# A change to a kernel

A Trainium2 kernel in raw Bass. Each change is traced through the code before it is run; then its result is given, and at the end why.

## The inputs

From the reference program:

~~~python
kernel_name = 'mk_gps_d1_gnn_r8_4f7cbd'
~~~

The reference program's inputs, by name, type and shape:

~~~text
x: float32 [6250, 256]
src: int32 [100000]
dst: int32 [100000]
edge_type_16: int32 [100000]
edge_weight1: float32 [100000, 1]
L0_gnn_weight: float32 [16, 256, 256]
L0_mix_Wqkv: float32 [256, 768]
L0_mix_Wproj: float32 [256, 256]
L0_mix_bproj: float32 [256]
L0_mix_ln_g: float32 [256]
L0_mix_ln_b: float32 [256]
L0_mix_Wg1: float32 [256, 64]
L0_mix_bg1: float32 [64]
L0_mix_Wg2: float32 [64, 256]
L0_mix_bg2: float32 [256]
L0_ffn_router_w: float32 [8, 256]
L0_ffn_w1: float32 [8, 256, 256]
L0_ffn_b1: float32 [8, 256]
L0_ffn_w2: float32 [8, 256, 256]
L0_ffn_b2: float32 [8, 256]
~~~

## The kernel

This version passes the check below. Parts that the changes do not touch are left out, as marked.

~~~python
from contextlib import ExitStack
import concourse.bass as bass
from concourse import mybir
ALU = mybir.AluOpType
ACT = mybir.ActivationFunctionType
AX = mybir.AxisListType
F32 = mybir.dt.float32
F32R = mybir.dt.float32r
I32 = mybir.dt.int32
U32 = mybir.dt.uint32
P = 128
EPS = 1e-5
HI, LO = 0, 1
PASSES = ((HI, HI), (LO, HI), (HI, LO))
class Tally:
    def __init__(self, sem):
        self.sem, self.n = sem, 0
    def inc(self, instruction):
        instruction.then_inc(self.sem, 1)
        self.n = self.n + 1
    def link(self, eng, instruction):
        self.inc(instruction)
        eng.wait_ge(self.sem, self.n)
def gps_layer(nc, x, src, dst, rel, norm, Wr, Wqkv, Wproj, bproj, ln_g, ln_b, Wg1, bg1, Wg2, bg2,
              router_w, w1, b1, w2, b2, out):
    N, C = x.shape
    E = src.shape[0]
    R = Wr.shape[0]
    X = router_w.shape[0]
    G = Wg1.shape[1]
    NT = -(-N // P)
    TAIL = N - (NT - 1) * P
    NP = NT // 2
    CC = C // P
# ... lines 35 to 38 left out
    WIN = P
    STEP = 32
    SHIFT = 2
    ET = NT * EPT
    ER = 112
    EB = ET // ER
    PAD_DST = -100000
    VW = P + 1
    KVW = C + CC * VW
    WC = 4
    AHEAD = 2 * X
# ... lines 50 to 60 left out
    with ctx:
        def sb(name, shape, dt, where=ctx):
            return where.enter_context(nc.sbuf_tensor(name, shape, dt))
        def sem(name):
            return ctx.enter_context(nc.semaphore(name))
        xres = sb("xres", [P, NT, C], F32)
# ... lines 67 to 74 left out
        ident = sb("ident", [P, P], F32)
# ... lines 76 to 82 left out
        b2s = sb("b2s", [X, C], F32)
        iota8 = sb("iota8", [P, X], F32)
        small = sb("small", [P, 160], F32)
        smallu = sb("smallu", [P, 2, X], U32)
# ... lines 87 to 112 left out
        tt = sb("tt", [P, 2, CC, 2 * P], F32R, two)
        xtp = sb("xtp", [P, 2, 2 * C], F32R, two)
        hgp = sb("hgp", [G, 2, P], F32, two)
        ht = [sb(f"ht{b}", [P, 2, CC, 2 * P], F32R, two) for b in range(2)]
        idxcur = sb("idxcur", [P, 2 * EPT], I32, two)
        bank = [ctx.enter_context(nc.psum_tensor(f"bank{b}", [P, 512], F32)) for b in range(8)]
# ... lines 119 to 125 left out
        stage = stg[:].rearrange("p (h j) c -> p h (j c)", h=2)
        slot = raw[:].rearrange("p a b -> p (a b)")[:, 0:SLOTS * KVW].rearrange(
            "p (s w) -> p s w", s=SLOTS)
        rs = raw[:].rearrange("p a b -> p (a b)")
        gate = rs[:, 0:512]
        ogf = rs[:, 512:1024]
        tn = rs[:, 1024:1536].rearrange("p (a c) -> p a c", a=2)
        acc = rs[:, 1536:2048].rearrange("p (a c) -> p a c", a=2)
        hf = [rs[:, 2048 + 512 * b:2560 + 512 * b] for b in range(2)]
        comb = rs[:, 3072:3072 + 2 * X].rearrange("p (a e) -> p a e", a=2)
        lg = rs[:, 3088:3088 + 2 * X].rearrange("p (a e) -> p a e", a=2)
        top = rs[:, 3104:3104 + 2 * X].rearrange("p (a e) -> p a e", a=2)
        idf = rs[:, 3120:3120 + 2 * X].rearrange("p (a e) -> p a e", a=2)
        cb2 = rs[:, 3136:3136 + 2 * X].rearrange("p (a e) -> p a e", a=2)
        ct = rs[0:X, 3200:3456]
        f_dsl, f_low, f_turn, f_same = rs[:, 0:ET], rs[:, 800:928], rs[:, 928:1056], rs[:, 1056:1184]
        f_dup = rs[:, 1184:1185]
        f_i = rs[:, 1188:1191].bitcast(I32)
        og = xtp[:].rearrange("p a b -> p (a b)").rearrange("p (h c n) -> p h c n", h=2, c=CC)
        b1c = cols[:, 0:2 * X]
        gcol, bcol, bg2c = cols[:, 16:18], cols[:, 18:20], cols[:, 20:22]
        bg2h = small[:, 0:2]
        s2 = small[:, 2:4]
        stats = small[:, 4:16].rearrange("p (a b) -> p a b", a=2)
        mv = small[:, 16:20].rearrange("p (a b) -> p a b", a=2)
        rstd = small[:, 20:22]
# ... lines 152 to 154 left out
        dlt = small[:, 28:30]
        th = small[:, 30:32]
# ... lines 157 to 173 left out
        dve_chain = sem("dve_chain")
# ... lines 175 to 207 left out
        gath = [sem(f"gath{g}") for g in range(4)]
        msg_hi = sem("msg_hi")
        msg_lo = sem("msg_lo")
        sel_done = sem("sel_done")
# ... lines 212 to 220 stand in the diff
        h_lo = sem("h_lo")
        y_mm = sem("y_mm")
        y_add = sem("y_add")
        out_st = sem("out_st")
        acc_free = sem("acc_free")
        dsl_st = sem("dsl_st")
        far_idx, far_dst, far_turn, far_row, far_uniq, far_in, far_msg, far_mm, far_sum, far_st, far_ld, far_x, \
            far_init = (sem("far_" + n) for n in ("idx", "dst", "turn", "row", "uniq", "in", "msg", "mm", "sum", "st",
                                                  "ld", "x", "init"))
        k_shift_diag = sem("k_shift_diag")
# ... lines 231 to 237 stand in the diff
        def edge_window(q):
            first = (STEP * q - WIN // 2) % P
            return dbl[:, (P - first) % P:(P - first) % P + P]
        def window_parts(q):
            return {0: [(64, 128, -1), (0, 64, 0)], 1: [(96, 128, -1), (0, 96, 0)],
                    2: [(0, 128, 0)], 3: [(32, 64, 0), (64, 128, 0), (0, 32, 1)]}[q]
        def apart(eng):
            eng.sem_inc(waited[eng_names.index(eng.engine)], 1)
        def first_phase_over(eng):
            eng.wait_ge(gnn_mm, 8 * NT)
            eng.wait_ge(bias_in, NT)
            eng.wait_ge(kmax_up, NT)
            eng.wait_ge(hgt_cp, NT)
            eng.wait_ge(kv_cp, 2 * NT)
            for b, n in ((0, NP + 1), (1, NP)):
                eng.wait_ge(xt_st[b], 16 * n)
                eng.wait_ge(kv_st[b], 16 * n)
                eng.wait_ge(hg_st[b], 16 * n)
        ADDS = {0: 2, 1: 2, 2: 1, 3: 3}
        @block.sync
        def _(sp):
            sp.wait_ge(cleared, 1)
            for a, v in ((src_r, src), (rel_r, rel), (dst_r, dst), (norm_r, norm.rearrange("e a -> (e a)"))):
                a3 = a.rearrange("p (b e) -> p b e", b=EB)
                first = (ER - SHIFT) * P
                sp.dma_start(a3[SHIFT:ER, 0, :], v[0:first].rearrange("(p e) -> p e", e=P)).then_inc(edges_in, 16)
                mid = first + (EB - 2) * ER * P
                sp.dma_start(a3[:, 1:EB - 1, :], v[first:mid].rearrange("(b p e) -> p b e", p=ER, e=P)).then_inc(edges_in, 16)
# ... lines 266 to 272 left out
            sp.dma_start(vrow[0:2 * X, :], b1.rearrange("x (a e) -> (x a) e", a=CC)).then_inc(vec_in, 16)
            sp.dma_start(bg1r, bg1.rearrange("(a e) -> a e", a=1)).then_inc(vec_in, 16)
            sp.dma_start(rwr[:], router_w).then_inc(vec_in, 16)
            sp.dma_start(b2s[:], b2).then_inc(vec_in, 16)
# ... lines 277 to 282 left out
            def stores(k, i, b):
                sp.wait_ge(xt_lo, k + 1)
                sp.dma_start(xt_d[bass.ds(k, 1)].rearrange("a p f -> (a p) f"),
                             halves(xt[b][:].rearrange("p h c n -> p (h c n)"))).then_inc(xt_st[b], 16)
                sp.wait_ge(kv_cp, 2 * k + 2)
                sp.dma_start(kv_d[bass.ds(k, 1)].rearrange("a p f -> (a p) f"), kvs[b][:]).then_inc(kv_st[b], 16)
                for h in range(2):
# ... lines 290 to 293 left out
                    if h == 0:
                        sp.wait_ge(hgt_cp, k + 1)
                        sp.dma_start(hg_d[bass.ds(k, 1)].rearrange("a p f -> (a p) f"), hgt[b][:]).then_inc(hg_st[b], 16)
# ... lines 297 to 304 left out
            def load_slots(i):
                for s in range(SLOTS):
                    if not isinstance(i, int) or i > 0:
                        sp.wait_ge(ctx_mm, SLOTS * (i - 1) + s + 1)
                    sp.dma_start(slot[:, s, :], kv_d[bass.ds(SLOTS * i + s, 1)].rearrange("a p f -> (a p) f")
                                 ).then_inc(kv_in[s], 16)
            load_slots(0)
            with sp.Fori(1, NT // SLOTS) as i:
                load_slots(i)
# ... lines 314 to 320 stand in the diff
                sp.wait_ge(y_add, 2 * X * p + X * nt + AHEAD)
                if nt == 2:
                    sp.dma_start(out[0:NP * 2 * P].rearrange("(a p) c -> p a c", p=P)[:, bass.ds(2 * p, 2), :],
                                 acc).then_inc(out_st, 16)
                else:
                    sp.dma_start(out[(NT - 1) * P:N, :], acc[0:TAIL, 0, :]).then_inc(out_st, 16)
            load_pair(0, 2)
            sp.sem_inc(acc_free, 1)
            with sp.Fori(1, NP) as p:
                load_pair(p, 2)
                store_pair(p - 1, 2)
                sp.wait_ge(out_st, 16 * p)
                sp.sem_inc(acc_free, 1)
            load_pair(NP, 1)
            store_pair(NP - 1, 2)
            sp.wait_ge(out_st, 16 * NP)
            sp.sem_inc(acc_free, 1)
            store_pair(NP, 1)
            sp.wait_ge(out_st, 16 * (NP + 1))
        @block.gpsimd
        def _(pool):
            pool.memset(ident[:], 0.0).then_inc(consts, 1)
            pool.memset(ones[:], 1.0).then_inc(consts, 1)
            pool.wait_ge(consts, 2)
            pool.affine_select(out=ident[:], in_=ident[:], compare_op=ALU.not_equal, fill=1.0, base=0,
                               pattern=[[-1, P]], channel_multiplier=1).then_inc(consts, 1)
            pool.iota(smallu[:, 0, :].bitcast(I32), pattern=[[1, X]], base=0, channel_multiplier=0).then_inc(consts, 1)
            pool.iota(raw[:, 0, 0:2 * P].bitcast(I32), pattern=[[0, 2], [1, P]], base=0,
                      channel_multiplier=0).then_inc(consts, 1)
            pool.iota(lo_i, pattern=[[STEP, ET // SUP], [0, SUP]], base=-WIN // 2,
                      channel_multiplier=0).then_inc(consts, 1)
            pool.wait_ge(consts, 6)
            pool.tensor_copy(iota8[:], smallu[:, 0, :].bitcast(I32)).then_inc(consts, 1)
# ... lines 354 to 359 left out
            pc = Tally(pool_chain)
# ... lines 361 to 364 left out
            def load_tail():
                pool.dma_start(xres[0:TAIL, NT - 1, :], x[(NT - 1) * P:N, :]).then_inc(x_in, 16)
# ... lines 367 to 445 left out
            def gathers(i, groups):
                for s in range(groups):
                    if s % 4 == 0:
                        for g in range(4):
                            if not isinstance(i, int) or i > 0:
                                pool.wait_ge(gath[g], 64 * (2 * i - 1 + s // 4))
                        pool.tensor_copy(idxcur[:, s * SUP:(s + 4) * SUP],
                                         gidx[:, bass.ds((8 * i + s) * SUP, 4 * SUP)]).then_inc(idx_cur, 1)
                        pool.wait_ge(idx_cur, 2 * i + s // 4 + 1)
                    if s >= 4 or not isinstance(i, int) or i > 0:
                        pool.wait_ge(msg_lo, SUP * (8 * i + s - 3))
                        apart(pool)
                    for j in range(SUP):
                        pool.indirect_dma_start(
# ... lines 460 to 467 stand in the diff
                pc.link(pool, pool.tensor_scalar(ve[:, 0:nt], mv[:, 0:nt, 1], EPS, None, ALU.add))
# ... lines 469 to 479 stand in the diff
            chunks = [Wr[WC * n:WC * n + WC] for n in range(4)] + \
                     [w[WC * n:WC * n + WC] for w in (w1, w2) for n in range(2)]
            def load_chunk(n):
# ... lines 483 to 485 left out
            def split_hi(n):
                act.wait_ge(raw_in[n % 2], 32 * (n // 2 + 1))
                act.copy(wreg[:, HI, n % 4].rearrange("p c r o -> p (c r o)"), raw[:, n % 2, :]).then_inc(w_hi, 1)
            act.wait_ge(dve_chain, EDGE_PREP)
# ... lines 490 to 494 left out
            act.copy(nrm[:, 0:4 * ER], bank[4][:, 0:4 * ER]).then_inc(setup_act, 1)
            act.copy(nrm[:, 4 * ER:ET], bank[5][:, 0:ET - 4 * ER]).then_inc(setup_act, 1)
            act.wait_ge(mixw_in, 64)
            act.copy(wkvg[:, HI, :, 0:2 * C], wkv_raw[:]).then_inc(setup_act, 1)
            act.copy(wproj[:, HI], wp_raw[:]).then_inc(setup_act, 1)
            act.wait_ge(dve_chain, WG1_READY)
            act.copy(wkvg[:, HI, :, 2 * C:2 * C + G], wg1_f[:]).then_inc(setup_act, 1)
            act.wait_ge(setup_pe, 4)
            act.copy(wqt[:].rearrange("p c n -> p (c n)"), bank[6][:]).then_inc(setup_act, 1)
# ... lines 504 to 519 left out
            def tile_act(k, i, b, more, nxt):
# ... lines 521 to 536 left out
                act.copy(hgt[b][:], bank[7][0:G, 0:P]).then_inc(hgt_cp, 1)
# ... lines 538 to 557 left out
            with act.Fori(0, NT // SLOTS) as i:
                exps(i)
            act.wait_ge(setup_pe, 8)
            act.mul(wqc[:, HI].rearrange("p c n -> p (c n)"), bank[4][:], 0.5).then_inc(setup_act, 1)
            first_phase_over(act)
            def msgs(i, s, first):
                S = 8 * i + s
                act.wait_ge(gath[s % 4], 64 * (2 * i + s // 4 + 1))
                if s >= 2 or not first:
                    act.wait_ge(edge_mm, S - 1)
# ... lines 568 to 592 stand in the diff
                    act.wait_ge(y_add, 2 * X * p + AHEAD)
# ... lines 594 to 620 stand in the diff
            dve.sem_inc(y_add, AHEAD)
            dve.memset(src_r, 0)
            dve.memset(rel_r, 0)
# ... lines 624 to 626 left out
            dve.memset(xres[96:P, NT - 1, :], 0.0)
# ... lines 628 to 682 left out
            def layer_norm(k, i, b):
# ... lines 684 to 686 left out
                xk = xres[:, bass.ds(k, 1), :].rearrange("p a c -> p (a c)")
# ... lines 688 to 729 left out
            base = ch.n
# ... lines 731 to 739 left out
            for c in range(CC):
                ins = dve.tensor_scalar(dg[:, c * P:(c + 1) * P], ident[:], kcol[:, c:c + 1], None, ALU.mult)
# ... lines 742 to 763 left out
            dve.scalar_tensor_tensor(out=wqc[:, LO].rearrange("p c n -> p (c n)"), in0=bank[4][:], scalar=0.5,
                                     in1=halves(wqc[:, HI].rearrange("p c n -> p (c n)")), op0=ALU.mult,
                                     op1=ALU.subtract).then_inc(wqc_done, 1)
            dve.wait_ge(dve_chain, FLAG_READY)
            far = dve.value_load(flag[0:1, 0:1], min_val=0, max_val=NT * P * R)
            with dve.If(far > 0):
# ... lines 770 to 772 left out
                with dve.Fori(0, ET) as t:
# ... lines 774 to 777 left out
                    dve.tensor_scalar(f_turn, ones[:], dcol, None, ALU.mult).then_inc(far_turn, 1)
# ... lines 779 to 781 left out
                    fch.link(dve, dve.tensor_reduce(f_dup, f_turn, AX.X, ALU.add))
                    dve.scalar_tensor_tensor(out=f_i[:, 2:3], in0=f_dup, scalar=float(FAR), in1=dcol,
                                             op0=ALU.mult, op1=ALU.add).then_inc(far_uniq, 1)
                    dve.wait_ge(far_in, 32 * t + 32)
                    dve.tensor_scalar(stg[:, 3, :], stg[:, 0, :], nrm[:, bass.ds(t, 1)], None,
                                      ALU.mult).then_inc(far_msg, 1)
                    dve.wait_ge(far_mm, t + 1)
                    dve.wait_ge(far_uniq, t + 1)
                    dve.tensor_tensor(stg[:, 2, :], bank[7][:, 0:C], stg[:, 1, :], ALU.add).then_inc(far_sum, 1)
                with dve.Fori(0, NT) as k:
                    dve.wait_ge(far_ld, 16 * k + 16 * (NT + 2))
                    xk = xres[:, bass.ds(k, 1), :]
                    dve.tensor_tensor(xk, xk, stg[:, 3:4, :], ALU.add).then_inc(far_x, 1)
            with dve.Else():
                dve.sem_inc(dve_chain, 3 * ET)
            ch.n = ch.n + 3 * ET
            def adds_before(S8, s):
                return 16 * S8 + 8 * (s // 4) + sum(ADDS[q] for q in range(s % 4)) - SKIPPED
            def msgs(i, s, first):
                S = 8 * i + s
                if s >= 2 or not first:
                    dve.wait_ge(edge_mm, S - 1)
                for j in range(SUP):
                    dve.tensor_scalar(sel[:, (s % 2) * SUP + j, :], edge_window(s % 4), dpr[:, bass.ds(SUP * S + j, 1)],
                                      None, ALU.is_equal).then_inc(sel_done, 1)
                for j in range(SUP):
                    m = (s % 2) * SUP + j
                    dve.wait_ge(msg_hi, SUP * S + j + 1)
                    dve.scalar_tensor_tensor(out=ml[:, m, :], in0=stg[:, (s % 4) * SUP + j, :],
                                             scalar=nrm[:, bass.ds(SUP * S + j, 1)], in1=halves(mh[:, m, :]),
                                             op0=ALU.mult, op1=ALU.subtract).then_inc(msg_lo, 1)
            def adds(i, s):
                dve.wait_ge(edge_mm, 8 * i + s + 1)
                if not (isinstance(i, int) and i == 0 and s == 0):
                    dve.wait_ge(edge_add, adds_before(i, s))
                for a, b, t in window_parts(s % 4):
                    if isinstance(i, int) and not 0 <= 2 * i + s // 4 + t < NT:
                        continue
# ... lines 820 to 839 stand in the diff
                    ch.inc(dve.bn_stats(stats[:, a, :], xres[:, bass.ds(2 * p + a, 1), :].rearrange("p a c -> p (a c)")))
                dve.wait_ge(dve_chain, ch.n)
# ... lines 842 to 873 stand in the diff
                for a in range(nt):
# ... lines 875 to 922 stand in the diff
            for a, (rows, at, need) in enumerate(((erow[:, 0, :], 0, 1), (erow[:, 1, :], 2, 2), (norm_r, 4, 2))):
                pe.wait_ge(dve_chain, need)
                for j in range(EB):
                    mm = pe.transpose(bank[at + j // 4][:, (j % 4) * ER:(j % 4 + 1) * ER],
                                      rows[:, j * P:(j + 1) * P], ident[0:ER, 0:ER])
                mm.then_inc(setup_pe, 1)
            pe.wait_ge(mixw_in, 64)
            for c in range(CC):
                for d in range(CC):
                    mm = pe.transpose(bank[6][:, c * C + d * P:c * C + (d + 1) * P],
                                      wq_raw[:, d, c * P:(c + 1) * P], ident[:])
            mm.then_inc(setup_pe, 1)
            pe.wait_ge(vec_in, 8 * 16)
            pe.transpose(bank[7][:, 0:22], vrow[0:22, :], ident[0:22, 0:22])
            for c in range(CC):
                mm = pe.transpose(bank[7][:, 32 + c * X:32 + (c + 1) * X], rwr[:, c * P:(c + 1) * P], ident[0:X, 0:X])
            mm.then_inc(setup_pe, 1)
            pe.wait_ge(dve_chain, WG1_READY)
# ... lines 941 to 945 left out
            def three(dst, stat, mov, k0=0, chunks=CC):
                n = 0
                for c in range(chunks):
                    for a, b in PASSES:
                        mm = pe.matmul(dst, stat(a, c), mov(b, c), start=(n == 0), stop=(n == 3 * chunks - 1))
                        n += 1
                return mm
            def turn(k, b):
# ... lines 954 to 956 left out
                for c in range(CC):
                    mm = pe.transpose(bank[0][:, c * P:(c + 1) * P], xn[b][:, c * P:(c + 1) * P], ident[:])
# ... lines 959 to 990 left out
            pe.wait_ge(dve_chain, MIXW_READY)
# ... lines 992 to 999 left out
            for c in range(CC):
                mm = pe.transpose(bank[0][:, c * P:(c + 1) * P], kmax[:, c * P:(c + 1) * P], ident[:])
            mm.then_inc(setup_pe, 1)
            pe.wait_ge(k_shift_diag, 2)
            pe.matmul(bank[1][:, 0:C], ones[:], dg[:], start=True, stop=True).then_inc(kmb_mm, 1)
            def contexts(i, first, last):
                for s in range(SLOTS):
                    pe.wait_ge(k_exp, SLOTS * i + s + 1)
                    rows = TAIL if last and s == SLOTS - 1 else P
                    for c in range(CC):
                        mm = pe.matmul(bank[2 + c][:, 0:VW], slot[0:rows, s, c * P:(c + 1) * P],
                                       slot[0:rows, s, C + c * VW:C + (c + 1) * VW],
                                       start=(first and s == 0), stop=(last and s == SLOTS - 1))
                    mm.then_inc(ctx_mm, 1)
            contexts(0, True, False)
            with pe.Fori(1, NT // SLOTS - 1) as i:
                contexts(i, False, False)
            contexts(NT // SLOTS - 1, False, True)
            pe.wait_ge(ctx_done, CC * NB)
            for d in range(CC):
                for c in range(CC):
                    mm = pe.matmul(bank[4][:, d * C + c * P:d * C + (c + 1) * P], wqt[:, c, d * P:(d + 1) * P],
                                   ctxbd[:, c, :], start=True, stop=True)
            mm.then_inc(setup_pe, 1)
            def adds_before(S8, s):
                return 16 * S8 + 8 * (s // 4) + sum(ADDS[q] for q in range(s % 4)) - SKIPPED
            def edges(i, s, first):
                S = 8 * i + s
                if s >= 2 or not first:
                    pe.wait_ge(edge_add, adds_before(i, s - 1) if s >= 1 else adds_before(i - 1, 7))
                pe.wait_ge(sel_done, SUP * S + SUP)
                for j in range(SUP):
                    m = (s % 2) * SUP + j
                    pe.wait_ge(msg_lo, SUP * S + j + 1)
# ... lines 1034 to 1110 stand in the diff
                with pe.Fori(0, ET) as t:
                    pe.wait_ge(far_turn, t + 1)
                    pe.transpose(bank[6][:, 0:P], f_turn, ident[:]).then_inc(far_row, 1)
# ... lines 1114 to 1146 stand in the diff
def kernel(**inputs):
    import numpy as _np
    import concourse.bacc as _bacc
    from concourse import mybir as _mybir
# ... lines 1151 to 1161 left out
~~~

## The check

Each version is built for the chip and then run in the instruction-level simulator with its race detector on. The run must end, and the outputs must be finite and agree with the reference within bounds. A version can fail by a data race, a semaphore race, a deadlock, NaN or inf, wrong values, a read of memory that it has not written, or a refusal by the build. The simulator fills memory that was never written with NaN and refuses most reads of bytes that still belong to an earlier tile.

## Change 1, to the kernel above

~~~diff
--- before.py
+++ after.py
@@ -212,9 +212,11 @@
         edge_mm = sem("edge_mm")
         edge_add = sem("edge_add")
         xtp_in = sem("xtp_in")
-        mix_pe = sem("mix_pe")
-        mix_act = sem("mix_act")
-        mix_dve = sem("mix_dve")
+        out_mm, gate_mm, gate_act, og_dve, og_hi, og_lo, proj_mm, tn_dve, tt_mm, tt_hi, tt_lo, logit_mm, gap_dve, \
+            gap_act, comb_dve, acc_dve, ct_mm, ct_act, b2_mm, b2_add = (sem(n) for n in (
+                "out_mm", "gate_mm", "gate_act", "og_dve", "og_hi", "og_lo", "proj_mm", "tn_dve", "tt_mm", "tt_hi",
+                "tt_lo", "logit_mm", "gap_dve", "gap_act", "comb_dve", "acc_dve", "ct_mm", "ct_act", "b2_mm",
+                "b2_add"))
         h_mm = sem("h_mm")
         h_act = sem("h_act")
         h_hi = sem("h_hi")
@@ -231,7 +233,6 @@
         kmb_mm = sem("kmb_mm")
         ctx_done = sem("ctx_done")
         wqc_done = sem("wqc_done")
-        tt_lo = sem("tt_lo")
         block = ctx.enter_context(nc.Block())
         def halves(t):
             return t.bitcast(F32)
@@ -314,7 +315,7 @@
             first_phase_over(sp)
             def load_pair(p, nt):
                 if not isinstance(p, int) or p > 0:
-                    sp.wait_ge(mix_pe, 7 * p - 4)
+                    sp.wait_ge(proj_mm, p)
                 sp.dma_start(halves(xtp[:, 0:nt, :]), xt_d[bass.ds(2 * p, nt)].rearrange("a p f -> p a f")).then_inc(xtp_in, 16)
                 sp.dma_start(hgp[:, 0:nt, :], hg_d[bass.ds(2 * p, nt)].rearrange("a p f -> p a f")).then_inc(xtp_in, 16)
             def store_pair(p, nt):
@@ -460,8 +461,8 @@
                             stg[:, (s % 4) * SUP + j, :], None, table,
                             bass.IndirectOffsetOnAxis(ap=idxcur[:, s * SUP + j:s * SUP + j + 1], axis=0),
                             bounds_check=NT * P * R - 1, oob_is_err=False).then_inc(gath[s % 4], 16)
-                    if (i if isinstance(i, int) else 1) > 0 and s == min(6, groups - 1):
-                        roots2(i - 1, 2)
+                    if s == 0 and not (isinstance(i, int) and i < 2):
+                        roots2(i - 2, 2)
             def roots2(p, nt):
                 pool.wait_ge(var2_ready, 2 * p + nt)
                 apart(pool)
@@ -469,11 +470,13 @@
                 pool.tensor_tensor(rstd[:, 0:nt], ve[:, 0:nt], half[:, 0:nt], ALU.pow).then_inc(rstd2_ready, 1)
             gathers(0, 8)
             base = pc.n
-            with pool.Fori(1, NP) as i:
-                pc.n = base + i - 1
+            gathers(1, 8)
+            with pool.Fori(2, NP) as i:
+                pc.n = base + i - 2
                 gathers(i, 8)
-            pc.n = base + NP - 1
+            pc.n = base + NP - 2
             gathers(NP, 4)
+            roots2(NP - 1, 2)
             roots2(NP, 1)
         @block.scalar
         def _(act):
@@ -568,25 +571,25 @@
                 for j in range(SUP):
                     act.activation(mh[:, (s % 2) * SUP + j, :], stg[:, (s % 4) * SUP + j, :], ACT.Copy,
                                    scale=nrm[:, bass.ds(SUP * S + j, 1)]).then_inc(msg_hi, 1)
-            def mix(p, nt):
-                n = nt * P
-                act.wait_ge(mix_pe, 7 * p + 2)
+            def cols2(t, n):
+                return t.rearrange("p (c n) -> p c n", c=CC)[:, :, 0:n]
+            def GATE(p, nt):
+                act.wait_ge(gate_mm, p + 1)
                 for c in range(CC):
-                    act.activation(gate[:, c * 256:c * 256 + n], bank[5][:, c * 256:c * 256 + n], ACT.Tanh,
-                                   bias=bg2h[:, c:c + 1], scale=0.5).then_inc(mix_act, 1)
-                act.wait_ge(mix_dve, 5 * p + 1)
-                act.copy(og[:, HI, :, 0:n], ogf.rearrange("p (c n) -> p c n", c=CC)[:, :, 0:n]).then_inc(mix_act, 1)
-            def prep(p, nt):
-                n = nt * P
-                act.wait_ge(mix_pe, 7 * p + 4)
-                act.copy(tt[:, HI, :, 0:n], bank[5][:].rearrange("p (c n) -> p c n", c=CC)[:, :, 0:n]).then_inc(mix_act, 1)
-            def route(p, nt):
-                act.wait_ge(mix_dve, 5 * p + 4)
-                act.activation(th[:, 0:nt], dlt[:, 0:nt], ACT.Tanh, scale=0.5).then_inc(mix_act, 1)
-                act.wait_ge(mix_pe, 7 * p + 6)
-                act.copy(ct[:, 0:nt * P], bank[5][0:X, 0:nt * P]).then_inc(mix_act, 1)
-            def gelus(p, e, nt):
-                n = nt * P
+                    act.activation(gate[:, c * 256:c * 256 + nt * P], bank[5][:, c * 256:c * 256 + nt * P], ACT.Tanh,
+                                   bias=bg2h[:, c:c + 1], scale=0.5).then_inc(gate_act, 1)
+                act.wait_ge(og_dve, p + 1)
+                act.copy(og[:, HI, :, 0:nt * P], cols2(ogf, nt * P)).then_inc(og_hi, 1)
+            def TURN(p, nt):
+                act.wait_ge(tt_mm, p + 1)
+                act.copy(tt[:, HI, :, 0:nt * P], cols2(bank[5][:], nt * P)).then_inc(tt_hi, 1)
+            def LOGIT(p, nt):
+                act.wait_ge(gap_dve, p + 1)
+                act.activation(th[:, 0:nt], dlt[:, 0:nt], ACT.Tanh, scale=0.5).then_inc(gap_act, 1)
+            def COMBT(p, nt):
+                act.wait_ge(ct_mm, p + 1)
+                act.copy(ct[:, 0:nt * P], bank[6][0:X, 0:nt * P]).then_inc(ct_act, 1)
+            def LAYER1(p, nt, e):
                 T = X * p + e
                 act.wait_ge(h_mm, T + 1)
                 if e == 0:
@@ -594,27 +597,17 @@
                 if e >= 2:
                     act.wait_ge(h_lo, T - 1)
                 for c in range(CC):
-                    act.activation(hf[e % 2][:, c * 256:c * 256 + n], bank[2 + e % 2][:, c * 256:c * 256 + n],
+                    act.activation(hf[e % 2][:, c * 256:c * 256 + nt * P], bank[2 + e % 2][:, c * 256:c * 256 + nt * P],
                                    ACT.Gelu, bias=b1c[:, 2 * e + c:2 * e + c + 1]).then_inc(h_act, 1)
                 act.wait_ge(h_act, 2 * T + 2)
                 if e >= 2:
                     act.wait_ge(y_mm, T - 1)
-                act.copy(ht[e % 2][:, HI, :, 0:n],
-                         hf[e % 2].rearrange("p (c n) -> p c n", c=CC)[:, :, 0:n]).then_inc(h_hi, 1)
-            def body(i, groups, first):
-                for s in range(groups):
-                    msgs(i, s, first)
-                    if not first:
-                        interleaved(s, i - 1, 2, groups, mix, prep, route, gelus)
-            body(0, 8, True)
-            with act.Fori(1, NP) as i:
-                body(i, 8, False)
-            body(NP, 4, False)
-            mix(NP, 1)
-            prep(NP, 1)
-            route(NP, 1)
-            for e in range(X):
-                gelus(NP, e, 1)
+                act.copy(ht[e % 2][:, HI, :, 0:nt * P], cols2(hf[e % 2], nt * P)).then_inc(h_hi, 1)
+            def slot_of(i, s, groups, p1, n1, p2, n2):
+                if s < groups:
+                    msgs(i, s, isinstance(i, int) and i == 0)
+                in_slot(s, p1, n1, p2, n2, GATE=GATE, TURN=TURN, LOGIT=LOGIT, COMBT=COMBT, LAYER1=LAYER1)
+            run(act, slot_of, NP)
         @block.vector
         def _(dve):
             ch = Tally(dve_chain)
@@ -820,20 +813,21 @@
                     k = 2 * i + s // 4 + t
                     xk = xres[a:b, bass.ds(k, 1), :].rearrange("p a c -> p (a c)")
                     dve.tensor_tensor(xk, bank[s % 2][a:b, 0:C], xk, ALU.add).then_inc(edge_add, 1)
-            def mix(p, nt):
+            def cols2(t, n):
+                return t.rearrange("p (c n) -> p c n", c=CC)[:, :, 0:n]
+            def GATE(p, nt):
                 n = nt * P
-                dve.wait_ge(mix_act, 6 * p + 2)
-                dve.scalar_tensor_tensor(out=ogf.rearrange("p (c n) -> p c n", c=CC)[:, :, 0:n],
-                                         in0=gate.rearrange("p (c n) -> p c n", c=CC)[:, :, 0:n], scalar=1.0,
-                                         in1=bank[4][:].rearrange("p (c n) -> p c n", c=CC)[:, :, 0:n],
-                                         op0=ALU.add, op1=ALU.mult).then_inc(mix_dve, 1)
-                dve.wait_ge(mix_act, 6 * p + 3)
-                dve.tensor_tensor(og[:, LO, :, 0:n], ogf.rearrange("p (c n) -> p c n", c=CC)[:, :, 0:n],
-                                  halves(og[:, HI, :, 0:n]), ALU.subtract).then_inc(mix_dve, 1)
-            def prep(p, nt):
-                n = nt * P
+                dve.wait_ge(gate_act, 2 * p + 2)
+                dve.wait_ge(out_mm, p + 1)
+                dve.scalar_tensor_tensor(out=cols2(ogf, n), in0=cols2(gate, n), scalar=1.0,
+                                         in1=cols2(bank[4][:], n), op0=ALU.add, op1=ALU.mult).then_inc(og_dve, 1)
+            def GATE_LOW(p, nt):
+                dve.wait_ge(og_hi, p + 1)
+                dve.tensor_tensor(og[:, LO, :, 0:nt * P], cols2(ogf, nt * P),
+                                  halves(og[:, HI, :, 0:nt * P]), ALU.subtract).then_inc(og_lo, 1)
+            def STATS(p, nt):
                 xp = xres[:, bass.ds(2 * p, nt), :]
-                dve.wait_ge(mix_pe, 7 * p + 3)
+                dve.wait_ge(proj_mm, p + 1)
                 ch.link(dve, dve.tensor_tensor(xp, bank[4][:].rearrange("p (a c) -> p a c", a=2)[:, 0:nt], xp, ALU.add))
                 apart(dve)
                 for a in range(nt):
@@ -842,32 +836,30 @@
                 apart(dve)
                 for a in range(nt):
                     dve.bn_aggr(mv[:, a, :], stats[:, a, :]).then_inc(var2_ready, 1)
+            def NORM(p, nt):
                 dve.wait_ge(rstd2_ready, p + 1)
                 for a in range(nt):
-                    ins = dve.tensor_scalar(tn[:, a, :], xres[:, bass.ds(2 * p + a, 1), :].rearrange("p a c -> p (a c)"),
-                                            mv[:, a, 0:1], rstd[:, a:a + 1], ALU.subtract, ALU.mult)
-                    ch.inc(ins)
-                dve.wait_ge(dve_chain, ch.n)
-                dve.wait_ge(acc_free, p + 1)
-                dve.tensor_tensor(acc[:, 0:nt], xp, tn[:, 0:nt], ALU.add).then_inc(mix_dve, 1)
-                dve.wait_ge(mix_act, 6 * p + 4)
-                dve.tensor_tensor(tt[:, LO, :, 0:n], bank[5][:].rearrange("p (c n) -> p c n", c=CC)[:, :, 0:n],
-                                  halves(tt[:, HI, :, 0:n]), ALU.subtract).then_inc(tt_lo, 1)
-            def route(p, nt):
-                dve.wait_ge(mix_pe, 7 * p + 5)
+                    dve.tensor_scalar(tn[:, a, :], xres[:, bass.ds(2 * p + a, 1), :].rearrange("p a c -> p (a c)"),
+                                      mv[:, a, 0:1], rstd[:, a:a + 1], ALU.subtract, ALU.mult).then_inc(tn_dve, 1)
+            def TURN_LOW(p, nt):
+                dve.wait_ge(tt_hi, p + 1)
+                dve.tensor_tensor(tt[:, LO, :, 0:nt * P], cols2(bank[5][:], nt * P),
+                                  halves(tt[:, HI, :, 0:nt * P]), ALU.subtract).then_inc(tt_lo, 1)
+            def LOGIT(p, nt):
+                dve.wait_ge(logit_mm, p + 1)
                 ch.link(dve, dve.tensor_copy(lg[:, 0:nt], bank[4][:, 0:nt * X].rearrange("p (a e) -> p a e", a=nt)))
                 apart(dve)
                 for a in range(nt):
                     ch.inc(dve.max(top[:, a, :], lg[:, a, :]))
                 dve.wait_ge(dve_chain, ch.n)
                 apart(dve)
+                dve.tensor_tensor(dlt[:, 0:nt], top[:, 0:nt, 0], top[:, 0:nt, 1], ALU.subtract).then_inc(gap_dve, 1)
                 for a in range(nt):
                     ch.inc(dve.max_index(smallu[:, a, :], top[:, a, :], lg[:, a, :]))
-                ch.inc(dve.tensor_tensor(dlt[:, 0:nt], top[:, 0:nt, 0], top[:, 0:nt, 1], ALU.subtract))
+            def COMB(p, nt):
                 dve.wait_ge(dve_chain, ch.n)
-                dve.tensor_copy(idf[:, 0:nt], smallu[:, 0:nt]).then_inc(mix_dve, 1)
-                dve.wait_ge(mix_act, 6 * p + 5)
-                dve.wait_ge(mix_dve, 5 * p + 4)
+                ch.inc(dve.tensor_copy(idf[:, 0:nt], smallu[:, 0:nt]))
+                dve.wait_ge(gap_act, p + 1)
                 ch.inc(dve.tensor_scalar(wa[:, 0:nt], th[:, 0:nt], 0.5, 0.5, ALU.mult, ALU.add))
                 ch.inc(dve.tensor_scalar(wb[:, 0:nt], th[:, 0:nt], -0.5, 0.5, ALU.mult, ALU.add))
                 dve.wait_ge(dve_chain, ch.n)
@@ -875,48 +867,47 @@
                     ch.inc(dve.tensor_scalar(cb2[:, a, :], iota8[:], idf[:, a, 0:1], wa[:, a:a + 1], ALU.is_equal, ALU.mult))
                     ch.inc(dve.tensor_scalar(lg[:, a, :], iota8[:], idf[:, a, 1:2], wb[:, a:a + 1], ALU.is_equal, ALU.mult))
                 dve.wait_ge(dve_chain, ch.n)
-                dve.tensor_tensor(comb[:, 0:nt], cb2[:, 0:nt], lg[:, 0:nt], ALU.add).then_inc(mix_dve, 1)
-                dve.wait_ge(mix_pe, 7 * p + 7)
-                ch.link(dve, dve.tensor_tensor(acc[:, 0:nt], bank[4][:].rearrange("p (a c) -> p a c", a=2)[:, 0:nt],
-                                               acc[:, 0:nt], ALU.add))
-            def h_low(p, e, nt):
+                dve.wait_ge(y_add, 2 * X * p + AHEAD)
+                dve.tensor_tensor(comb[:, 0:nt], cb2[:, 0:nt], lg[:, 0:nt], ALU.add).then_inc(comb_dve, 1)
+                dve.wait_ge(acc_free, p + 1)
+                dve.tensor_tensor(acc[:, 0:nt], xres[:, bass.ds(2 * p, nt), :], tn[:, 0:nt], ALU.add).then_inc(acc_dve, 1)
+            def BIAS2(p, nt):
+                dve.wait_ge(b2_mm, p + 1)
+                dve.wait_ge(acc_dve, p + 1)
+                dve.tensor_tensor(acc[:, 0:nt], bank[7][:].rearrange("p (a c) -> p a c", a=2)[:, 0:nt],
+                                  acc[:, 0:nt], ALU.add).then_inc(b2_add, 1)
+            def LOW(p, nt, e):
                 n = nt * P
                 dve.wait_ge(h_hi, X * p + e + 1)
-                dve.tensor_tensor(ht[e % 2][:, LO, :, 0:n],
-                                  hf[e % 2].rearrange("p (c n) -> p c n", c=CC)[:, :, 0:n],
+                dve.tensor_tensor(ht[e % 2][:, LO, :, 0:n], cols2(hf[e % 2], n),
                                   halves(ht[e % 2][:, HI, :, 0:n]), ALU.subtract).then_inc(h_lo, 1)
-            def y_in(p, e, nt):
+            def ADD(p, nt, e):
                 dve.wait_ge(y_mm, X * p + e + 1)
-                if e > 0:
+                if e == 0:
+                    dve.wait_ge(b2_add, p + 1)
+                else:
                     dve.wait_ge(y_add, 2 * X * p + nt * e + AHEAD)
                 for a in range(nt):
                     dve.scalar_tensor_tensor(out=acc[:, a, :], in0=bank[6 + e % 2][:, a * C:(a + 1) * C],
                                              scalar=comb[:, a, e:e + 1], in1=acc[:, a, :], op0=ALU.mult,
                                              op1=ALU.add).then_inc(y_add, 1)
-            def expert(p, e, nt):
-                h_low(p, e, nt)
-                if e > 0:
-                    y_in(p, e - 1, nt)
-                if e == X - 1:
-                    y_in(p, e, nt)
-            def body(i, groups, first):
-                for s in range(groups):
-                    msgs(i, s, first)
-                    adds(i, s)
-                    if not first:
-                        interleaved(s, i - 1, 2, groups, mix, prep, route, expert)
-            body(0, 8, True)
-            base = ch.n
-            with dve.Fori(1, NP) as i:
-                ch.n = base + CHAIN2 * (i - 1)
-                body(i, 8, False)
-            ch.n = base + CHAIN2 * (NP - 1)
-            body(NP, 4, False)
-            mix(NP, 1)
-            prep(NP, 1)
-            route(NP, 1)
-            for e in range(X):
-                expert(NP, e, 1)
+            def slot_of(i, s, groups, p1, n1, p2, n2):
+                if not isinstance(i, int) and s == 0:
+                    ch.n = ch.base + CHAIN2 * (i - 2)
+                if s < groups:
+                    msgs(i, s, isinstance(i, int) and i == 0)
+                if s == 0 and not (isinstance(i, int) and i == 0):
+                    if groups:
+                        adds(i - 1, 7)
+                elif 0 < s <= groups:
+                    adds(i, s - 1)
+                in_slot(s, p1, n1, p2, n2, GATE=GATE, GATE_LOW=GATE_LOW, STATS=STATS, NORM=NORM, TURN_LOW=TURN_LOW,
+                        LOGIT=LOGIT, COMB=COMB, BIAS2=BIAS2, LOW=LOW, ADD=ADD)
+            def before_loop():
+                ch.base = ch.n
+            def after_loop():
+                ch.n = ch.base + CHAIN2 * (NP - 2)
+            run(dve, slot_of, NP, before_loop, after_loop)
         @block.tensor
         def _(pe):
             pe.wait_ge(consts, 8)
@@ -1034,77 +1025,80 @@
                     pe.matmul(bank[s % 2][:, 0:C], sel[:, m, :], mh[:, m, :], start=(j == 0), stop=False)
                     mm = pe.matmul(bank[s % 2][:, 0:C], sel[:, m, :], ml[:, m, :], start=False, stop=(j == SUP - 1))
                 mm.then_inc(edge_mm, 1)
-            def mix(p, nt):
+            def OUT(p, nt):
                 n = nt * P
                 pe.wait_ge(xtp_in, 32 * p + 32)
-                pe.wait_ge(y_add, 2 * X * p + AHEAD)
+                if not isinstance(p, int) or p > 0:
+                    pe.wait_ge(gap_dve, p)
+                    pe.wait_ge(tt_lo, p)
                 for v in range(CC):
                     mm = three(bank[4][:, v * 256:v * 256 + n], lambda a, c: wqc[:, a, c, v * P:(v + 1) * P],
                                lambda h, c: xtp[:, 0:nt, h * C + c * P:h * C + (c + 1) * P])
-                mm.then_inc(mix_pe, 1)
+                mm.then_inc(out_mm, 1)
                 for v in range(CC):
                     mm = pe.matmul(bank[5][:, v * 256:v * 256 + n], wg2[:, v * P:(v + 1) * P],
                                    hgp[:, 0:nt, :].rearrange("p a n -> p (a n)"), start=True, stop=True)
-                mm.then_inc(mix_pe, 1)
-                pe.wait_ge(mix_dve, 5 * p + 2)
+                mm.then_inc(gate_mm, 1)
+            def PROJ(p, nt):
+                pe.wait_ge(og_lo, p + 1)
                 for a in range(nt):
                     mm = three(bank[4][:, a * C:(a + 1) * C], lambda h, c: og[:, h, c, a * P:(a + 1) * P],
                                lambda h, c: wproj[:, h, c, :])
-                mm.then_inc(mix_pe, 1)
-            def prep(p, nt):
-                pe.wait_ge(mix_dve, 5 * p + 3)
+                mm.then_inc(proj_mm, 1)
+            def TURN(p, nt):
+                pe.wait_ge(tn_dve, 2 * p + nt)
                 for a in range(nt):
                     for c in range(CC):
                         mm = pe.transpose(bank[5][:, c * 256 + a * P:c * 256 + (a + 1) * P],
                                           tn[:, a, c * P:(c + 1) * P], ident[:])
-                mm.then_inc(mix_pe, 1)
-            def route(p, nt):
+                mm.then_inc(tt_mm, 1)
+            def LOGIT(p, nt):
                 pe.wait_ge(tt_lo, p + 1)
                 for a in range(nt):
                     for m in range(2 * CC):
                         h, c = m // CC, m % CC
                         mm = pe.matmul(bank[4][:, a * X:(a + 1) * X], halves(tt[:, h, c, a * P:(a + 1) * P]),
                                        rwt[:, c, :], start=(m == 0), stop=(m == 2 * CC - 1))
-                mm.then_inc(mix_pe, 1)
-                pe.wait_ge(mix_dve, 5 * p + 5)
-                for a in range(nt):
-                    mm = pe.transpose(bank[5][0:X, a * P:(a + 1) * P], comb[:, a, :], ident[:])
-                mm.then_inc(mix_pe, 1)
-                pe.wait_ge(mix_act, 6 * p + 6)
-                for a in range(nt):
-                    mm = pe.matmul(bank[4][:, a * C:(a + 1) * C], ct[:, a * P:(a + 1) * P], b2s[:],
+                mm.then_inc(logit_mm, 1)
+            def COMBT(p, nt):
+                pe.wait_ge(comb_dve, p + 1)
+                for a in range(nt):
+                    mm = pe.transpose(bank[6][0:X, a * P:(a + 1) * P], comb[:, a, :], ident[:])
+                mm.then_inc(ct_mm, 1)
+            def BIAS2(p, nt):
+                pe.wait_ge(ct_act, p + 1)
+                for a in range(nt):
+                    mm = pe.matmul(bank[7][:, a * C:(a + 1) * C], ct[:, a * P:(a + 1) * P], b2s[:],
                                    start=True, stop=True)
-                mm.then_inc(mix_pe, 1)
-            def layer1(p, e, nt):
+                mm.then_inc(b2_mm, 1)
+            def LAYER1(p, nt, e):
                 n = nt * P
-                T = X * p + e
-                if e >= 2:
-                    pe.wait_ge(h_act, 2 * T - 2)
+                if e == 0:
+                    pe.wait_ge(y_add, 2 * X * p + AHEAD)
+                    pe.wait_ge(tt_lo, p + 1)
+                else:
+                    if e >= 2:
+                        pe.wait_ge(h_act, 2 * (X * p + e) - 2)
                 for v in range(CC):
                     mm = three(bank[2 + e % 2][:, v * 256:v * 256 + n],
                                lambda a, c: wreg[:, a, e // WC, c, e % WC, v * P:(v + 1) * P],
                                lambda h, c: tt[:, h, c, 0:n])
                 mm.then_inc(h_mm, 1)
-            def layer2(p, e, nt):
-                T = X * p + e
-                pe.wait_ge(h_lo, T + 1)
+            def LAYER2(p, nt, e):
+                pe.wait_ge(h_lo, X * p + e + 1)
                 if e >= 2:
                     pe.wait_ge(y_add, 2 * X * p + nt * (e - 1) + AHEAD)
+                elif e == 1:
+                    pe.wait_ge(b2_add, p + 1)
                 for a in range(nt):
                     mm = three(bank[6 + e % 2][:, a * C:(a + 1) * C], lambda h, c: ht[e % 2][:, h, c, a * P:(a + 1) * P],
                                lambda h, c: wreg[:, h, 2 + e // WC, c, e % WC, :])
                 mm.then_inc(y_mm, 1)
-            def expert(p, e, nt):
-                layer1(p, e, nt)
-                if e > 0:
-                    layer2(p, e - 1, nt)
-                if e == X - 1:
-                    layer2(p, e, nt)
-            def body(i, groups, first):
-                for s in range(groups):
-                    edges(i, s, first)
-                    if not first:
-                        interleaved(s, i - 1, 2, groups, mix, prep, route, expert)
+            def slot_of(i, s, groups, p1, n1, p2, n2):
+                in_slot(s, p1, n1, p2, n2, OUT=OUT, PROJ=PROJ, TURN=TURN, LOGIT=LOGIT, COMBT=COMBT, BIAS2=BIAS2,
+                        LAYER1=LAYER1, LAYER2=LAYER2)
+                if s < groups:
+                    edges(i, s, isinstance(i, int) and i == 0)
             pe.wait_ge(dve_chain, FLAG_READY)
             far = pe.value_load(flag[0:1, 0:1], min_val=0, max_val=NT * P * R)
             with pe.If(far > 0):
@@ -1114,33 +1108,47 @@
                     pe.wait_ge(far_msg, t + 1)
                     pe.matmul(bank[7][:, 0:C], f_same, stg[:, 3, :], start=True, stop=True).then_inc(far_mm, 1)
             pe.wait_ge(wqc_done, 1)
-            body(0, 8, True)
-            with pe.Fori(1, NP) as i:
-                body(i, 8, False)
-            body(NP, 4, False)
-            mix(NP, 1)
-            prep(NP, 1)
-            route(NP, 1)
-            for e in range(X):
-                expert(NP, e, 1)
+            run(pe, slot_of, NP)
 EDGE_PREP = 13
 WG1_READY = EDGE_PREP + 7
 FLAG_READY = WG1_READY + 2
 MIXW_READY = FLAG_READY + 3
-CHAIN2 = 18
+CHAIN2 = 15
 SKIPPED = 2
-def interleaved(s, p, nt, groups, mix, prep, route, expert):
-    if s == 1:
-        mix(p, nt)
-    if s == 2:
-        prep(p, nt)
-        route(p, nt)
-    if groups == 8:
-        for e in {3: (0, 1), 4: (2,), 5: (3, 4), 6: (5,), 7: (6, 7)}.get(s, ()):
-            expert(p, e, nt)
-    elif s == 3:
-        for e in range(8):
-            expert(p, e, nt)
+SLOTS_OF_PAIR = (
+    ("-COMB", "-LAYER1 0", "-COMBT", "-LOW 0", "-LAYER1 1", "-BIAS2", "-LOW 1"),
+    ("-LAYER2 0", "-LAYER1 2", "+OUT", "-ADD 0", "-LOW 2"),
+    ("-LAYER2 1", "-LAYER1 3", "+GATE", "-LAYER2 2", "-ADD 1", "+GATE_LOW", "-LOW 3"),
+    ("-LAYER1 4", "-LAYER2 3", "-ADD 2", "-LAYER1 5", "+PROJ", "-LOW 4", "-ADD 3", "-LOW 5"),
+    ("-LAYER2 4", "-LAYER1 6", "+STATS", "-LAYER2 5", "-ADD 4", "-LOW 6", "-ADD 5"),
+    ("-LAYER1 7", "+NORM", "-LAYER2 6", "-LOW 7", "-ADD 6"),
+    ("+TURN", "-LAYER2 7", "+TURN_LOW", "-ADD 7"),
+    ("+LOGIT",),
+)
+def in_slot(s, p1, n1, p2, n2, **steps):
+    for entry in SLOTS_OF_PAIR[s]:
+        name, *expert = entry[1:].split()
+        p, nt = (p1, n1) if entry[0] == "+" else (p2, n2)
+        if nt and name in steps:
+            steps[name](p, nt, *map(int, expert))
+def run(eng, slot_of, pairs, before_loop=None, after_loop=None):
+    for s in range(8):
+        slot_of(0, s, 8, None, 0, None, 0)
+    for s in range(8):
+        slot_of(1, s, 8, 0, 2, None, 0)
+    if before_loop:
+        before_loop()
+    with eng.Fori(2, pairs) as i:
+        for s in range(8):
+            slot_of(i, s, 8, i - 1, 2, i - 2, 2)
+    if after_loop:
+        after_loop()
+    for s in range(8):
+        slot_of(pairs, s, 4, pairs - 1, 2, pairs - 2, 2)
+    for s in range(8):
+        slot_of(pairs + 1, s, 0, pairs, 1, pairs - 1, 2)
+    for s in range(8):
+        slot_of(pairs + 2, s, 0, None, 0, pairs, 1)
 _INS = ['x', 'src', 'dst', 'edge_type_16', 'edge_weight1', 'L0_gnn_weight', 'L0_mix_Wqkv', 'L0_mix_Wproj',
         'L0_mix_bproj', 'L0_mix_ln_g', 'L0_mix_ln_b', 'L0_mix_Wg1', 'L0_mix_bg1', 'L0_mix_Wg2', 'L0_mix_bg2',
         'L0_ffn_router_w', 'L0_ffn_w1', 'L0_ffn_b1', 'L0_ffn_w2', 'L0_ffn_b2']
~~~

### Trace

1. Hunks in order.
 - Semaphores: `mix_pe`, `mix_act`, `mix_dve` go and twenty names come, one per step. The separate `tt_lo = sem("tt_lo")` line goes.
 - SP: `load_pair` waits `proj_mm, p`.
 - Pool: `roots2(i - 2, 2)` runs after group 0; `gathers(1, 8)` is peeled; `pc.n` bases change.
 - ACT, DVE and PE: steps are split. COMBT moves to bank 6 and BIAS2 to bank 7; `adds` lag one slot; `acc` is formed in COMB.
 - Constants: `CHAIN2 = 15`; the table `SLOTS_OF_PAIR`; `in_slot`; `run`, with pairs p1=i-1 and p2=i-2.

2. Semaphores: the net growth is 16. The Trainium skill gives 256 per core. The printed names plus the omitted lines show no sign of reaching that, though the total cannot be formed.

3. Coverage of `run`. Iteration 1 does "+" of pair 0. Loop iterations 2..NP-1 do "+" i-1 and "-" i-2. Then come NP (4 groups), NP+1 ("+" NP with nt=1, "-" NP-1) and NP+2 ("-" NP with nt=1). Every pair gets each half once.

4. Does `CHAIN2` match? STATS gives 1 link + 2 bn_stats = 3. LOGIT gives 1 + 2 max + 2 max_index = 5. COMB gives idf 1, wa/wb 2, cb2/lg 4 = 7. The sum is 15. `before_loop` stores the base after STATS(0) and LOGIT(0). At i=2, COMB(0) waits for exactly that base, which includes its max_index. After the loop, base + 15*(NP-2) covers iterations 2..NP-1. The old 18 also counted two tn, one dlt and one acc while leaving idf out: 18-4+1=15. The count agrees.

5. `pc.n`: the loop sets base+i-2 and `roots2` links once, giving NP-2 increments, then base+NP-2. `gathers(NP, 4)` does roots2(NP-2); NP-1 and NP follow.
 Could Pool block NORM? NORM(p) sits in slot 5 of iteration p+1. Pool reaches roots2(p) in gathers(p+2), after group 0, whose wait is `SUP * (8 * i + s - 3)`. That is messages through slot 4 of iteration p+1, which DVE issues before STATS and NORM. Gathers for slots 5 to 7 are already out, needing messages only through slot 3. No cycle.

6. Lagged adds. DVE slot s runs msgs(s), adds(s-1), then steps; s=0 runs `adds(i - 1, 7)`. At NP, s=4 satisfies `0 < s <= groups`, so adds(NP,3) runs. With groups=0 none is repeated.
 PE edges(s) waits adds_before(s-1), meaning adds through s-2, the last user of bank s%2. DVE adds(s-1) needs edges(s-1), which PE issues before its slot-s steps. This is consistent.
 Does STATS(p) read a tile still being added to? Tile 2p+1=2i-1 last receives adds(i,0) and adds(i,1), with t=-1, in DVE slots 1 and 2. In slot 3, adds(i,2) waits `edge_add` through (i,1). STATS in slot 4 is later. adds(i-1,7) with t=1 goes to tile 2i, another pair. For tile 2NP, adds(NP,3) is followed by completion waits on later DVE links before STATS(NP).

7. Bank 4 (OUT, PROJ, LOGIT): PROJ waits `og_lo`, after GATE's read. LOGIT waits `tt_lo`, after STATS's linked read. OUT(p+1) waits `gap_dve` ≥ p+1; dlt comes after the linked lg copy. Bank 5: OUT also waits `tt_lo`, issued after ACT's `tt_hi` and DVE's read. TURN waits `tn_dve`, which follows proj and hence GATE's reads. The bank-sharing hazard named in the Trainium skill's PSUM page is closed here.

8. Banks 6 and 7, newly shared. COMBT(p) waits `comb_dve`; COMB first waits `y_add, 2 * X * p + AHEAD`, so ADD 6 and 7 of p-1 have read both banks. LAYER2 0 overwrites bank 6 after PE has passed `ct_act` in BIAS2, so ACT has read bank 6. LAYER2 1 waits `b2_add, p + 1`. LAYER2 e≥2 waits adds through e-2. For banks 2 and 3, `h_act` ≥ 2(Xp+e)-2 equals completion of e-2; e=0 waits y_add, covering the previous pair's experts 6 and 7.

9. Is single `tt` overwritten while pair p-1 still uses it? LAYER1 7(p-1) is in slot 5 and TURN(p) in slot 6. ACT writes tt after `tt_mm`, and the Trainium skill's TensorE page states that matmuls start and complete in program order, so LAYER1 7 has finished.

10. `og` aliases `xtp`. ACT writes og after `gate_mm`, behind OUT. DMA for p waits proj_mm ≥ p, so PROJ(p-1) has read og and the gate matmul has read hgp. The old value 7p-4 = 7(p-1)+3 marked that same step.

11. Scratch in raw. tn(p) is read by TURN and by COMB(p) in slot 0 of p+2; NORM(p+1) is in slot 5 of that iteration. DVE has by then waited tt_hi for TURN's read. Its own read-after-write in COMB is covered by tn_dve → tt_mm → tt_hi. lg is overwritten in COMB only after the wait that includes max_index. dlt is rewritten after `gap_act`. th is rewritten after gap_dve, behind the waited wa/wb. hf and ht follow `h_lo` and `y_mm` at T-1, and y_add for e<2. mv and rstd follow var2_ready and rstd2_ready.

12. SP and acc. SP iteration p loads p, stores p-1 after y_add, and gives acc_free p+1. COMB(p), in iteration p+2, needs it; ADD 7(p-1) is in slot 6 of p+1. acc is written only after the store. OUT(p+1) in p+2 needs load p+1, released by PROJ(p) and store p-1, both in p+1. No cycle.

13. Is the table a topological order across engines? LAYER1 2 on ACT needs LOW 0 and LAYER2 0, both earlier. LAYER1 3 needs LOW 1 and LAYER2 1. LAYER2 2 needs LOW 2 and ADD 0. In slot 3, LAYER1 5 needs LOW 3 and LAYER2 3, placed before it. LAYER2 5 (slot 4) needs LOW 5 and ADD 3. LAYER2 7 needs LOW 7 and ADD 5. Every dependency precedes its user. With nt=1 the y_add waits scale by nt: 2X·NP + e + AHEAD, ending at the store's X.

14. Weighing. No count, alias or order fails. The riskiest new access is COMBT and BIAS2 in the expert banks 6 and 7, closed by `dve.wait_ge(y_add, 2 * X * p + AHEAD)` in COMB and by `pe.wait_ge(b2_add, p + 1)`. The remaining doubt is in the omitted lines. The forecast is that it passes.

Verdict before the run: it passes the check (chance of passing: 87 in 100).

### Result

The version failed with a data race.

~~~text
RaceCondition: Single-core race (core 0)
READ(xres) without proper synchronization with prior op WRITE(xres) which is DVE instruction #616, but this READ is only synchronized with DVE instructions through #615.
Prior Instruction I-2599 : DVE TensorTensor wait:S[edge_mm]>=1 out=[dt.float32@xres_set:[[12544, 64], [1, 256]]] in=[dt.float32@bank0_set:[[512, 64], [1, 256]], dt.float32@xres_set:[[12544, 64], [1, 256]]] op=AluOpType.add  update:S[edge_add]++1
Current Instruction I-2615 : DVE TensorTensor wait:S[edge_add]>=0 out=[dt.float32@xres_set:[[12544, 96], [1, 256]]] in=[dt.float32@bank1_set:[[512, 96], [1, 256]], dt.float32@xres_set:[[12544, 96], [1, 256]]] op=AluOpType.add  update:S[edge_add]++1
~~~

## Trying a fix

The READ is the first add of `adds(0, 1)`, rows 0 to 95 of `xres` from `bank1`; the unseen WRITE, #616, is the one add of `adds(0, 0)`. Its wait is `edge_add` >= 0, because `adds_before(0, 1)` is 2 - SKIPPED = 0. Only one add, the t=-1 part of group 0, has been skipped by then, so one has run and the count should be 1. Formerly `adds(0, 0)` preceded `msgs(0, 1)`, so `msg_lo`, then `edge_mm` >= 2, covered it. The lagged call `adds(i, s - 1)` puts the add after those messages and removes that cover. The repair here supplies the true prefix count. Correcting the formula keeps the lag. The tensor engine's copy has the same slip in the wait of `edges(0, 2)` and is mended too.

~~~diff
--- before.py
+++ after.py
@@ -790,5 +790,6 @@
             ch.n = ch.n + 3 * ET
             def adds_before(S8, s):
-                return 16 * S8 + 8 * (s // 4) + sum(ADDS[q] for q in range(s % 4)) - SKIPPED
+                skipped = min(s, SKIPPED) if isinstance(S8, int) and S8 == 0 else SKIPPED
+                return 16 * S8 + 8 * (s // 4) + sum(ADDS[q] for q in range(s % 4)) - skipped
             def msgs(i, s, first):
                 S = 8 * i + s
@@ -1014,5 +1015,6 @@
             mm.then_inc(setup_pe, 1)
             def adds_before(S8, s):
-                return 16 * S8 + 8 * (s // 4) + sum(ADDS[q] for q in range(s % 4)) - SKIPPED
+                skipped = min(s, SKIPPED) if isinstance(S8, int) and S8 == 0 else SKIPPED
+                return 16 * S8 + 8 * (s // 4) + sum(ADDS[q] for q in range(s % 4)) - skipped
             def edges(i, s, first):
                 S = 8 * i + s
~~~

`adds(0, 1)` and `edges(0, 2)` now wait for 1, which `adds(0, 0)` supplies; every other count stays as it was. No deadlock arises: `adds(0, 0)` needs only `edges(0, 0)`. The increment of `adds(0, 1)` is ordered after the one that the new tensor engine wait counts, so it is no semaphore race. The remaining risk is a second fault that the early stop hid, in the re-staged pair steps or the left-out lines. Chance of passing: 82 in 100.

The patched version passed the check.

The run confirms that an exact first count removes the race and that the rest of change 1 passes the check; the patched version was not run on a chip. The patch cures the fault for the check and keeps the lag. The tensor engine's mend was not tested alone and repeats an order that `msg_lo` already gives. The forecast's "needs only `edges(0, 0)`" is false: in DVE's queue `adds(0, 0)` also follows `msgs(0, 1)`, which waits for `msg_hi`.

## Why change 1 failed

The rule comes from the Trainium skill's VectorE page: the DRAIN does not make a same-engine read-after-write safe, and the checker wants the second add ordered after the first by a semaphore wait, directly or through another engine. Before the change the slot order supplied that wait through PE.

That page also measured that one intervening DVE op removes the staleness, and all of `msgs(0, 2)` lies between the two adds. No harm to the result on a chip is therefore expected; this was not run.

On a chip. Only the checker objects to this; by the code and the pages no harm to the result on a chip follows (not run).

The trace in hindsight. Step 6 went wrong. It closed the PE side of the lagged adds with "This is consistent" and the DVE side with "`edge_add` through (i,1)", which is the wait at s = 2. It assumed that `adds_before` was exact everywhere and never evaluated it at i = 0, s = 1.

The printed `window_parts`, the `continue` for out-of-range tiles, `ADDS` and `SKIPPED = 2` were enough to compare the count with the adds issued. Following `edge_mm` back to slot 1's `msg_lo` would then have shown that the move removed the only other ordering.

The claim that PE's `edges(s)` waits for adds through s-2 is also false at i = 0, s = 2 in the failing version. Bank 0 is still protected there, because slot 2's `sel_done` and `msg_lo` come from DVE instructions issued after `adds(0, 0)`. Step 14's "No count, alias or order fails" inherits the error.

To carry over. When a change reorders steps on one engine, evaluate each closed-form wait count at the first trips where parts are skipped, and check whether a wait that is too low was covered only by the old order through another engine's semaphore.
